# Order of the key-score and position-score matmuls in the tensor engine's per-batch slot loop, and the hand-over from the prologue to it

A Trainium2 kernel in raw Bass, reviewed for correctness before it was run.

## The reference

~~~python
import numpy as np
import jax
import jax.numpy as jnp
def _softmax(x, axis=-1):
    return jax.nn.softmax(x, axis=axis)
def _gelu(x):
    return jax.nn.gelu(x, approximate=True)
def _silu(x):
    return jax.nn.silu(x)
def _sigmoid(x):
    return jax.nn.sigmoid(x)
def _layernorm(x, axis=-1, eps=1e-05):
    m = jnp.mean(x, axis=axis, keepdims=True)
    v = jnp.var(x, axis=axis, keepdims=True)
    return (x - m) / jnp.sqrt(v + eps)
def _scatter_add(tgt, idx, src, axis=0):
    return tgt.at[idx].add(src)
def _segment_sum(src, seg, n):
    return jax.ops.segment_sum(src, seg, n)
kernel_name = 'mk_early_fusion_embed_d1_tok_img512_r4_3cd7f2'
def setup_inputs(seed: int=0):
    np.random.seed(seed)
    _w = jnp.asarray
    def _rec_inputs():
        import jax
        import jax.numpy as jnp
        _rk = jax.random.key(seed)
        x = -0.000356955 + 1 * jax.random.normal(jax.random.fold_in(_rk, 1), (8, 3, 224, 224), jnp.float32)
        x_txt = jax.random.randint(jax.random.fold_in(_rk, 51), (8, 512), 0, 12564, jnp.int32)
        return (x, x_txt)
    x, x_txt = _rec_inputs()
    def _L0_tok_setup():
        import jax, jax.numpy as jnp
        import numpy as np
        key = jax.random.key(seed)
        k1, k2, k3 = jax.random.split(key, 3)
        B, C, H, W = (128, 3, 224, 224)
        E, p = (128, 16)
        K = C * p * p
        img = jax.random.normal(k1, (B, C, H, W), dtype=jnp.float32)
        w = jax.random.normal(k2, (E, K), dtype=jnp.float32) * (1.0 / np.sqrt(K))
        b = jax.random.normal(k3, (E,), dtype=jnp.float32)
        return {'img': img, 'w': w, 'b': b, 'patch_size': p}
    _L0_tok_all = _L0_tok_setup()
    _L0_tok_in = {k: v for k, v in _L0_tok_all.items() if k in ('w', 'b')}
    del _L0_tok_all
    def _L0_txt_setup():
        import jax, jax.numpy as jnp
        import numpy as np
        VOCAB = 50257
        D_MODEL = 128
        B, S = (4, 1024)
        key = jax.random.key(seed)
        k_ids, k_w = jax.random.split(key)
        token_ids = jax.random.randint(k_ids, (B, S), 0, VOCAB, dtype=jnp.int64 if jax.config.jax_enable_x64 else jnp.int32)
        w = jax.random.truncated_normal(k_w, -3.0, 3.0, (VOCAB, D_MODEL), dtype=jnp.float32)
        return {'token_ids': token_ids, 'w': w}
    _L0_txt_all = _L0_txt_setup()
    _L0_txt_in = {k: v for k, v in _L0_txt_all.items() if k in ('w',)}
    del _L0_txt_all
    def _L0_attn_setup():
        import jax, jax.numpy as jnp
        import numpy as np
        DIM = 128
        HEADS = 8
        HEAD_DIM = DIM // HEADS
        def sinusoidal_pe(length, d_model):
            pos = jnp.arange(length, dtype=jnp.float32)[:, None]
            div = jnp.exp(jnp.arange(0, d_model, 2, dtype=jnp.float32) * (-jnp.log(jnp.float32(10000.0)) / d_model))
            ang = pos * div
            return jnp.stack([jnp.sin(ang), jnp.cos(ang)], axis=-1).reshape(length, d_model)
        def relative_shift(pos_score):
            B, H, N, M = pos_score.shape
            padded = jnp.pad(pos_score, ((0, 0), (0, 0), (0, 0), (1, 0)))
            padded = padded.reshape(B, H, M + 1, N)
            return padded[:, :, 1:].reshape(B, H, N, M)
        key = jax.random.key(seed)
        ks = jax.random.split(key, 7)
        B, N = (8, 256)
        s = lambda fan: 1.0 / np.sqrt(fan)
        x = jax.random.normal(ks[0], (B, N, DIM), dtype=jnp.float32)
        Wqkv = jax.random.normal(ks[1], (DIM, 3 * DIM), dtype=jnp.float32) * s(DIM)
        Wpos = jax.random.normal(ks[2], (DIM, DIM), dtype=jnp.float32) * s(DIM)
        xav = np.sqrt(6.0 / (HEADS + HEAD_DIM))
        u_bias = jax.random.uniform(ks[3], (HEADS, HEAD_DIM), dtype=jnp.float32, minval=-xav, maxval=xav)
        v_bias = jax.random.uniform(ks[4], (HEADS, HEAD_DIM), dtype=jnp.float32, minval=-xav, maxval=xav)
        Wproj = jax.random.normal(ks[5], (DIM, DIM), dtype=jnp.float32) * s(DIM)
        bproj = jax.random.normal(ks[6], (DIM,), dtype=jnp.float32) * 0.01
        return {'x': x, 'Wqkv': Wqkv, 'Wpos': Wpos, 'u_bias': u_bias, 'v_bias': v_bias, 'Wproj': Wproj, 'bproj': bproj}
    _L0_attn_all = _L0_attn_setup()
    _L0_attn_in = {k: v for k, v in _L0_attn_all.items() if k in ('Wqkv', 'Wpos', 'u_bias', 'v_bias', 'Wproj', 'bproj')}
    del _L0_attn_all
    def _L0_ffn_setup():
        import jax, jax.numpy as jnp
        import numpy as np
        def _haar_dwt2(x):
            a = x[:, ::2, ::2]
            b = x[:, ::2, 1::2]
            c = x[:, 1::2, ::2]
            d = x[:, 1::2, 1::2]
            ll = (a + b + c + d) * 0.5
            lh = (a + b - c - d) * 0.5
            hl = (a - b + c - d) * 0.5
            hh = (a - b - c + d) * 0.5
            return (ll, lh, hl, hh)
        def _haar_idwt2(ll, lh, hl, hh):
            a = (ll + lh + hl + hh) * 0.5
            b = (ll + lh - hl - hh) * 0.5
            c = (ll - lh + hl - hh) * 0.5
            d = (ll - lh - hl + hh) * 0.5
            B, H2, W2 = ll.shape
            out = jnp.zeros((B, 2 * H2, 2 * W2), ll.dtype)
            out = out.at[:, ::2, ::2].set(a)
            out = out.at[:, ::2, 1::2].set(b)
            out = out.at[:, 1::2, ::2].set(c)
            out = out.at[:, 1::2, 1::2].set(d)
            return out
        def _interp_linear_last(x, m):
            n = x.shape[-1]
            pos = jnp.linspace(0.0, 1.0, m, dtype=x.dtype) * (n - 1)
            i0 = jnp.clip(jnp.floor(pos).astype(jnp.int32), 0, n - 2)
            w = pos - i0.astype(x.dtype)
            return x[..., i0] * (1.0 - w) + x[..., i0 + 1] * w
        key = jax.random.key(seed)
        k0, k1, k2 = jax.random.split(key, 3)
        b, f, c, hidden = (128, 64, 128, 512)
        x = jax.random.normal(k0, (b, f, c), dtype=jnp.float32)
        fc1_w = jax.random.normal(k1, (hidden, c), dtype=jnp.float32) * 0.02
        fc1_b = jnp.zeros((hidden,), dtype=jnp.float32)
        fc2_w = jax.random.normal(k2, (c // 2, hidden), dtype=jnp.float32) * 0.02
        fc2_b = jnp.zeros((c // 2,), dtype=jnp.float32)
        return {'x': x, 'fc1_w': fc1_w, 'fc1_b': fc1_b, 'fc2_w': fc2_w, 'fc2_b': fc2_b}
    _L0_ffn_all = _L0_ffn_setup()
    _L0_ffn_in = {k: v for k, v in _L0_ffn_all.items() if k in ('fc1_w', 'fc1_b', 'fc2_w', 'fc2_b')}
    del _L0_ffn_all
    return {'x': x, 'x_txt': x_txt, 'L0_tok_w': _L0_tok_in['w'], 'L0_tok_b': _L0_tok_in['b'], 'L0_txt_w': _L0_txt_in['w'], 'L0_attn_Wqkv': _L0_attn_in['Wqkv'], 'L0_attn_Wpos': _L0_attn_in['Wpos'], 'L0_attn_u_bias': _L0_attn_in['u_bias'], 'L0_attn_v_bias': _L0_attn_in['v_bias'], 'L0_attn_Wproj': _L0_attn_in['Wproj'], 'L0_attn_bproj': _L0_attn_in['bproj'], 'L0_ffn_fc1_w': _L0_ffn_in['fc1_w'], 'L0_ffn_fc1_b': _L0_ffn_in['fc1_b'], 'L0_ffn_fc2_w': _L0_ffn_in['fc2_w'], 'L0_ffn_fc2_b': _L0_ffn_in['fc2_b']}
def reference(x, x_txt, L0_tok_w, L0_tok_b, L0_txt_w, L0_attn_Wqkv, L0_attn_Wpos, L0_attn_u_bias, L0_attn_v_bias, L0_attn_Wproj, L0_attn_bproj, L0_ffn_fc1_w, L0_ffn_fc1_b, L0_ffn_fc2_w, L0_ffn_fc2_b):
    import jax
    import jax.numpy as jnp
    def _L0_tok_ref(img, w, b, patch_size):
        import jax, jax.numpy as jnp
        import numpy as np
        B, C, H, W = img.shape
        p = patch_size
        Hp, Wp = (H // p, W // p)
        S = Hp * Wp
        patches = img.reshape(B, C, Hp, p, Wp, p)
        patches = patches.transpose(0, 2, 4, 1, 3, 5).reshape(B, S, C * p * p)
        out = jnp.einsum('bsk,ek->bse', patches, w) + b
        return out
    def _L0_txt_ref(token_ids, w):
        import jax, jax.numpy as jnp
        import numpy as np
        VOCAB = 50257
        D_MODEL = 128
        B, S = (4, 1024)
        return jnp.take(w, token_ids, axis=0)
    def _L0_attn_ref(x, Wqkv, Wpos, u_bias, v_bias, Wproj, bproj):
        import jax, jax.numpy as jnp
        import numpy as np
        DIM = 128
        HEADS = 8
        HEAD_DIM = DIM // HEADS
        def sinusoidal_pe(length, d_model):
            pos = jnp.arange(length, dtype=jnp.float32)[:, None]
            div = jnp.exp(jnp.arange(0, d_model, 2, dtype=jnp.float32) * (-jnp.log(jnp.float32(10000.0)) / d_model))
            ang = pos * div
            return jnp.stack([jnp.sin(ang), jnp.cos(ang)], axis=-1).reshape(length, d_model)
        def relative_shift(pos_score):
            B, H, N, M = pos_score.shape
            padded = jnp.pad(pos_score, ((0, 0), (0, 0), (0, 0), (1, 0)))
            padded = padded.reshape(B, H, M + 1, N)
            return padded[:, :, 1:].reshape(B, H, N, M)
        B, N, C = x.shape
        scale = HEAD_DIM ** (-0.5)
        qkv = (x @ Wqkv).reshape(B, N, 3, HEADS, HEAD_DIM)
        q = qkv[:, :, 0].transpose(0, 2, 1, 3)
        k = qkv[:, :, 1].transpose(0, 2, 1, 3)
        v = qkv[:, :, 2].transpose(0, 2, 1, 3)
        pe = sinusoidal_pe(N, C)
        p = (pe @ Wpos).reshape(N, HEADS, HEAD_DIM)
        content = jnp.einsum('bhnd,bhmd->bhnm', q + u_bias[None, :, None, :], k)
        pos_score = jnp.einsum('bhnd,mhd->bhnm', q + v_bias[None, :, None, :], p)
        pos_score = relative_shift(pos_score)
        attn = jax.nn.softmax((pos_score + content) * scale, axis=-1)
        out = jnp.einsum('bhnm,bhmd->bhnd', attn, v).transpose(0, 2, 1, 3).reshape(B, N, C)
        return out @ Wproj + bproj
    def _L0_ffn_ref(x, fc1_w, fc1_b, fc2_w, fc2_b):
        import jax, jax.numpy as jnp
        import numpy as np
        def _haar_dwt2(x):
            a = x[:, ::2, ::2]
            b = x[:, ::2, 1::2]
            c = x[:, 1::2, ::2]
            d = x[:, 1::2, 1::2]
            ll = (a + b + c + d) * 0.5
            lh = (a + b - c - d) * 0.5
            hl = (a - b + c - d) * 0.5
            hh = (a - b - c + d) * 0.5
            return (ll, lh, hl, hh)
        def _haar_idwt2(ll, lh, hl, hh):
            a = (ll + lh + hl + hh) * 0.5
            b = (ll + lh - hl - hh) * 0.5
            c = (ll - lh + hl - hh) * 0.5
            d = (ll - lh - hl + hh) * 0.5
            B, H2, W2 = ll.shape
            out = jnp.zeros((B, 2 * H2, 2 * W2), ll.dtype)
            out = out.at[:, ::2, ::2].set(a)
            out = out.at[:, ::2, 1::2].set(b)
            out = out.at[:, 1::2, ::2].set(c)
            out = out.at[:, 1::2, 1::2].set(d)
            return out
        def _interp_linear_last(x, m):
            n = x.shape[-1]
            pos = jnp.linspace(0.0, 1.0, m, dtype=x.dtype) * (n - 1)
            i0 = jnp.clip(jnp.floor(pos).astype(jnp.int32), 0, n - 2)
            w = pos - i0.astype(x.dtype)
            return x[..., i0] * (1.0 - w) + x[..., i0 + 1] * w
        b, f, c = x.shape
        ll, lh, hl, hh = _haar_dwt2(x)
        ll_up = _interp_linear_last(ll, c)
        h = jax.nn.gelu(jnp.einsum('bfc,hc->bfh', ll_up, fc1_w) + fc1_b, approximate=False)
        ll_new = jnp.einsum('bfh,oh->bfo', h, fc2_w) + fc2_b
        return _haar_idwt2(ll_new, lh, hl, hh)
    h = _L0_tok_ref(x, L0_tok_w, L0_tok_b, 16)
    h = jnp.concatenate([h, _L0_txt_ref(x_txt, L0_txt_w)], axis=1)
    h = h + _L0_attn_ref(_layernorm(h, axis=-1), L0_attn_Wqkv, L0_attn_Wpos, L0_attn_u_bias, L0_attn_v_bias, L0_attn_Wproj, L0_attn_bproj)
    h = h + _L0_ffn_ref(_layernorm(h, axis=-1), L0_ffn_fc1_w, L0_ffn_fc1_b, L0_ffn_fc2_w, L0_ffn_fc2_b)
    return h
_drawn_inputs = setup_inputs
def setup_inputs(seed=0):
    import zlib
    import numpy as np
    out = dict(_drawn_inputs(seed))
    spreads = {'L0_ffn_fc1_b': (0.0, 0.8), 'L0_ffn_fc2_b': (0.0, 0.284)}
    factors = {'L0_attn_v_bias': 3.536,
     'L0_attn_bproj': 6.121,
     'L0_ffn_fc1_w': 4.712,
     'L0_ffn_fc2_w': 3.995}
    for name, (base, spread) in spreads.items():
        noise = np.random.default_rng([zlib.crc32(name.encode()), seed]).standard_normal(out[name].shape)
        drawn = base * np.exp(spread * noise) if base else spread * noise
        out[name] = jnp.asarray(drawn.astype(out[name].dtype))
    for name, factor in factors.items():
        out[name] = (out[name] * factor).astype(out[name].dtype)
    return out
~~~

## The kernel before

This version passed the check below.

Parts that the change does not touch are left out, as marked.

~~~python
from contextlib import ExitStack
import concourse.bass as bass
from concourse import mybir
F32 = mybir.dt.float32
BF16 = mybir.dt.bfloat16
I32 = mybir.dt.int32
ALU = mybir.AluOpType
ACT = mybir.ActivationFunctionType
AXIS_X = mybir.AxisListType.X
BATCH = 8
CH = 128
HEADS = 8
DH = CH // HEADS
IMG = 196
TXT = 512
SEQ = IMG + TXT
TILES = 6
TP = SEQ // TILES
HALF = SEQ // 2
KP = 6
HID = 512
LOW = CH // 2
EPS = 1e-5
SCALE = DH**-0.5
GROUP = 4
ROWS = 120
STEPS = 6
SLOTS = 6
Q_PARTS = (0, 0, 0, 1, 1, 2)
K_PARTS = (0, 1, 2, 0, 1, 0)
PACKED = SLOTS * DH
EXTRA = 3
VW = 32
UNITS = HEADS // GROUP
# ... lines 35 to 55 left out
SIDE = {"emb": 1, "emb_turn": 2, "norm_turn": 2, "proj": 4, "v": 2, "heads": 3, "back": 2, "out": 2,
        "low": 1, "fc1": 4, "fc2": 1}
HALF_TILES = TILES // 2
CHUNKS = HID // 128
LOWS = TILES // 2
SPLITS = (0, 1)
SPLIT_Q, SPLIT_K = SPLITS
SLOTS_U = STEPS * GROUP
SLOTS_B = UNITS * SLOTS_U
HALF_Q = STEPS // 2 * ROWS
STEPS_B = UNITS * STEPS
THIRD = 2 * GROUP
THIRDS_U = SLOTS_U // THIRD
THIRDS_B = UNITS * THIRDS_U
LEAD = 20
LAG = 2
PV_FROM = 2
COLS = 2 * ROWS
PAIR = 2
RAW_RING = 4
PAIRS_B = SLOTS_B // PAIR
SHIFT_RING = 3
EARLY_EMB, EARLY_TURN, EARLY_SQUARE = 4, 6, 14
FIN_STEPS = 8
PRESETS = RAW_RING + 2 * UNITS
AT_PROJ = (4, 5, 27, 29)
AT_HEADS = (9, 10, 11)
AT_BACK = (13, 14)
AT_OUT = (16, 17)
AT_LOW = 26
AT_FC1 = (28, 30, 32, 33)
AT_EMB = (34, 35)
AT_EMB_TURN = (36, 37)
AT_FC2 = (38, 39, 40, 41, 42, 43)
AT_V = (44, 45)
AT_NORM_TURN = (46, 47)
AT_FIRST = (6, 29)
AT_REST = (7, 30)
AT_SECOND = (8, 31)
AT_LAST = (9, 32)
AT_FIN_MEAN, AT_FIN_SQUARE, AT_FIN_VAR, AT_FIN_LOW = 18, 20, 22, 25
AT_GELU = 34
AT_MEAN, AT_SQUARE, AT_VAR = 38, 40, 42
# ... lines 99 to 103 left out
def layer(nc, io, out):
    dram = {name: nc.dram_tensor("scratch_" + name, shape, dt, kind="Internal").ap() for name, shape, dt in (
        ("raw", (UNITS, GROUP, SEQ * (SEQ + 1)), F32),
    )}
    with ExitStack() as ctx:
        def sb(name, shape, dt=F32):
            return ctx.enter_context(nc.sbuf_tensor("s_" + name, shape, dt))
        def psum(name, shape, dt=F32):
            return ctx.enter_context(nc.psum_tensor(name, shape, dt))
        def sem(name):
            return ctx.enter_context(nc.semaphore(name))
# ... lines 115 to 194 left out
        pos_scored = sem("pos_scored")
        pos_read = sem("pos_read")
        key_scored = sem("key_scored")
        summed = sem("summed")
# ... lines 199 to 387 left out
            center(1)
            normalize(1)
            pool.wait_ge(finish_consts_in, 16 * 7)
            def batch(b):
                before, next_, after = exists(b - 1), exists(b + 1), exists(b + 2)
                if before:
                    add_bias(b - 1)
                move_h(b)
                if next_:
                    keep_h(b + 1)
                if after:
                    gather(b + 2)
                spread_v(b, 1)
                if before:
                    fin_center(b - 1)
                    fin_normalize(b - 1)
                if after:
                    center(b + 2)
                    normalize(b + 2)
                if before:
                    store_result(b - 1)
                if next_:
                    spread_v(b + 1, 0)
            batch(0)
            with pool.Fori(1, BATCH - 2) as b:
                batch(b)
            batch(BATCH - 2)
            batch(BATCH - 1)
            add_bias(BATCH - 1)
            fin_center(BATCH - 1)
            fin_normalize(BATCH - 1)
            store_result(BATCH - 1)
        @block.tensor
        def _(pe):
            side = {"emptied": None}
            def fill(job, b, i=0, bank=None):
                if bank is not None:
                    return bank
                if side["emptied"] is not None:
                    pe.wait_ge(*side["emptied"])
                side["emptied"] = (emptied[job], reached(job, b, i))
                return ps_side[:]
            def embed(b, half):
                if half == 0:
                    fill("emb", b)
                    pe.wait_ge(patches_in, count(b, 16, 16))
                for c in range(half * KP // 2, (half + 1) * KP // 2):
                    last = pe.matmul(ps_side[:, 0:IMG], tok_w[:, c, :], patches[:, c, :],
                                     start=(c == 0), stop=(c == KP - 1))
                if half == 1:
                    last.then_inc(filled["emb"], 1)
            def turn_embedding(b, a):
                fill("emb_turn", b, a)
                pe.wait_ge(emptied["emb"], reached("emb", b))
                alone(pe)
                for i in range(3):
                    j = 3 * a + i
                    n = (IMG - j + TILES - 1) // TILES
                    last = pe.transpose(three(CH)[0:n, i, :], emb_t[:, j:IMG:TILES], ident[:])
                last.then_inc(filled["emb_turn"], 1)
            def turn_normed(b, a):
                fill("norm_turn", b, a)
                pe.wait_ge(normed_ok, count(b, 1, 1))
                for i in range(3):
                    last = pe.transpose(three(TP)[:, i, :], normed[:, 3 * a + i, :], ident[0:TP, 0:TP])
                last.then_inc(filled["norm_turn"], 1)
            def project(b, i):
                fill("proj", b, i)
                pe.wait_ge(emptied["norm_turn"], reached("norm_turn", b, 1))
                m, a = i // 2, i % 2
                pe.matmul(ps_side[:, 0:HALF], w_qkv[:, m * CH:(m + 1) * CH],
                          normed_t[:, a * HALF:(a + 1) * HALF], start=True, stop=True).then_inc(filled["proj"], 1)
            def project_v(b, a):
                fill("v", b, a)
                pe.wait_ge(emptied["norm_turn"], reached("norm_turn", b, 1))
                for i in range(3):
                    last = pe.matmul(three(CH)[0:TP, i, :], normed_t[:, 3 * a + i:SEQ:TILES],
                                     w_qkv[:, 2 * CH:3 * CH], start=True, stop=True)
                last.then_inc(filled["v"], 1)
            def turn_heads(b, c, bank=None):
                bank = fill("heads", b, c, bank)
                pe.wait_ge(out_read, count(b, THIRDS_B, THIRDS_B))
                for i in range(2):
                    for g in range(UNITS):
                        at = (i * UNITS + g) * 128
                        last = pe.transpose(bank[0:TP, at:at + 128], out_t[g][:, 2 * c + i:SEQ:TILES], ident[:])
                last.then_inc(filled["heads"], 1)
            def turn_back(b, a, bank=None):
                bank = fill("back", b, a, bank)
                pe.wait_ge(emptied["heads"], reached("heads", b, 2))
                for i in range(3):
                    last = pe.transpose(three(TP, bank)[:, i, :], heads[:, 3 * a + i, :], ident[0:TP, 0:TP])
                last.then_inc(filled["back"], 1)
            def project_out(b, a, bank=None):
                bank = fill("out", b, a, bank)
                pe.wait_ge(emptied["back"], reached("back", b, 1))
                for i in range(3):
                    last = pe.matmul(three(CH, bank)[0:TP, i, :], heads_n[:, 3 * a + i, :], w_proj[:],
                                     start=True, stop=True)
                last.then_inc(filled["out"], 1)
            def turn_low(b, bank=None):
                bank = fill("low", b, 0, bank)
                pe.wait_ge(low_ok, count(b, 1, 1))
                alone(pe)
                for s in range(LOWS):
                    last = pe.transpose(bank[0:LOW, s * TP:(s + 1) * TP], low[:, s, :], ident[0:TP, 0:TP])
                last.then_inc(filled["low"], 1)
            def widen(b, c, bank=None):
                bank = fill("fc1", b, c, bank)
                pe.wait_ge(emptied["low"], reached("low", b))
                pe.matmul(bank[:, 0:LOWS * TP], w_up[:, c * 128:(c + 1) * 128], low_t[:],
                          start=True, stop=True).then_inc(filled["fc1"], 1)
            def narrow(b, i):
                s, half = i // 2, i % 2
                if i == 0:
                    fill("fc2", b)
                    pe.wait_ge(activated, count(b, 1, 1))
                for c in range(half * CHUNKS // 2, (half + 1) * CHUNKS // 2):
                    last = pe.matmul(ps_side[0:TP, s * LOW:(s + 1) * LOW], hidden[:, c, s * TP:(s + 1) * TP],
                                     fc2_t[:, c, :], start=(c == 0), stop=(c == CHUNKS - 1))
                if i == 2 * LOWS - 1:
                    last.then_inc(filled["fc2"], 1)
            def score_positions(b, n, bank=ps_pos, before=0):
                g, t, hh = n // SLOTS_U % UNITS, n // GROUP % STEPS, n % GROUP
                if t in (0, STEPS // 2) and hh == 0:
                    pe.wait_ge(q_in[g][t // (STEPS // 2)], count(b, 16 * SLOTS, 16 * SLOTS * (n // SLOTS_B + 1)))
                if (used := count(b, SLOTS_B, n - before)) is not None:
                    pe.wait_ge(pos_read, used)
                rows = rows_of(t)
                for a in range(2):
                    last = pe.matmul(bank[0:rows, a, 0:HALF], q_pack[g][:, hh, t * ROWS:t * ROWS + rows],
                                     pos_pack[:, g * GROUP + hh, a * HALF:(a + 1) * HALF], start=True, stop=True)
                last.then_inc(pos_scored, 1)
            def score_keys(b, n):
                g, t, hh = n // SLOTS_U, n // GROUP % STEPS, n % GROUP
                if t == 0 and hh == 0:
                    pe.wait_ge(k_in[g], count(b, 16 * SLOTS, 16 * SLOTS))
                if (used := count(b, SLOTS_B, n)) is not None:
                    pe.wait_ge(summed, used)
                rows = rows_of(t)
                for a in range(2):
                    last = pe.matmul(ps_key[0:rows, a, 0:HALF], q_pack[g][0:PACKED, hh, t * ROWS:t * ROWS + rows],
                                     k_pack[g][:, hh, a * HALF:(a + 1) * HALF], start=True, stop=True)
                last.then_inc(key_scored, 1)
            def turn(b, n):
                t, hh = n // GROUP % STEPS, n % GROUP
                rows = rows_of(t)
                pe.wait_ge(lowered, count(b, SLOTS_B, n + 1))
                if (used := count(b, SLOTS_B, n)) is not None:
                    pe.wait_ge(expd, used)
                for j in range(TILES):
                    last = pe.transpose(tiles3(ps_turn, ROWS)[0:TP, j // 3, j % 3, 0:rows],
                                        shifted[n // GROUP % SHIFT_RING][0:rows, hh, j:SEQ:TILES],
                                        ident[0:rows, 0:rows])
                last.then_inc(turned, 1)
            def weigh(b, m, j):
                u = m // THIRDS_U
                cols_ = rows_of(m * 2 % STEPS) + rows_of(m * 2 % STEPS + 1)
                if j == 0:
                    pe.wait_ge(expd, count(b, SLOTS_B, THIRD * (m + 1)))
                    if (used := count(b, THIRDS_B, m)) is not None:
                        pe.wait_ge(out_read, used)
                    pe.wait_ge(v_spread, count(b, UNITS, u + 1))
                for hh in range(GROUP):
                    last = pe.matmul(ps_out[hh * VW:(hh + 1) * VW, 0:cols_], v_ones[u % UNITS][:, j, hh, :],
                                     probs_t[m % 2][0:TP, hh, j, 0:cols_], start=(j == 0), stop=(j == TILES - 1))
                if j == TILES - 1:
                    last.then_inc(weighed, 1)
            def tail(b, n):
                if exists(b, n - LAG, SLOTS_B):
                    turn(b, n - LAG)
                j = n % THIRD - PV_FROM
                if 0 <= j < TILES and exists(b, n - THIRD, SLOTS_B):
                    weigh(b, n // THIRD - 1, j)
            def side_jobs(b, n):
                before, next_, after = exists(b - 1), exists(b + 1), exists(b + 2)
                if next_ and n in AT_PROJ:
                    project(b + 1, AT_PROJ.index(n))
                if before and n in AT_HEADS:
                    turn_heads(b - 1, AT_HEADS.index(n))
                if before and n in AT_BACK:
                    turn_back(b - 1, AT_BACK.index(n))
                if before and n in AT_OUT:
                    project_out(b - 1, AT_OUT.index(n))
                if after and n in AT_EMB:
                    embed(b + 2, AT_EMB.index(n))
                if after and n in AT_EMB_TURN:
                    turn_embedding(b + 2, AT_EMB_TURN.index(n))
                if before and n == AT_LOW:
                    turn_low(b - 1)
                if before and n in AT_FC1:
                    widen(b - 1, AT_FC1.index(n))
                if before and n in AT_FC2:
                    narrow(b - 1, AT_FC2.index(n))
                if next_ and n in AT_V:
                    project_v(b + 1, AT_V.index(n))
                if after and n in AT_NORM_TURN:
                    turn_normed(b + 2, AT_NORM_TURN.index(n))
            def batch(b):
                for n in range(SLOTS_B):
                    if exists(b, n + LEAD, SLOTS_B):
                        score_positions(b, n + LEAD)
                    score_keys(b, n)
                    tail(b, n)
                    side_jobs(b, n)
            pe.wait_ge(consts_in, 16 * 3)
            for half in range(2):
                embed(0, half)
            pe.wait_ge(more_consts_in, 16 * 5)
            for a in range(2):
                last = pe.matmul(ps_pos[:, a, 0:HALF], w_pos, pe_t[:, a * HALF:(a + 1) * HALF],
                                 start=True, stop=True)
            last.then_inc(pos_projected, 1)
            for a in range(2):
                turn_embedding(0, a)
            pe.wait_ge(no_bias, 1)
            pe.wait_ge(first_part, 1)
            for a in range(2):
                last = pe.matmul(ps_turn[0:HEADS, a, 0:HALF], v_less_u, rest[:, a * HALF:(a + 1) * HALF],
                                 start=True, stop=True)
            last.then_inc(bias_made, 1)
            pe.wait_ge(finish_consts_in, 16 * 7)
            pe.matmul(ps_key[0:LOW, 0, :], interp_t, fc1_t, start=True, stop=True).then_inc(up_done, 1)
            for a in range(2):
                turn_normed(0, a)
            for i in range(4):
                project(0, i)
            for a in range(2):
                project_v(0, a)
            pe.wait_ge(pos_in, 16 * (UNITS * SLOTS + EXTRA))
            pe.wait_ge(presets, PRESETS)
            pe.wait_ge(up_ok, 1)
            for n in range(LEAD):
                score_positions(0, n, (ps_pos, ps_key)[n % 2], before=1)
                if n in (EARLY_EMB, EARLY_EMB + 1):
                    embed(1, n - EARLY_EMB)
                if n in (EARLY_TURN, EARLY_TURN + 1):
                    turn_embedding(1, n - EARLY_TURN)
                if n >= LEAD - 2:
                    turn_normed(1, n - LEAD + 2)
            batch(0)
            with pe.Fori(1, BATCH - 2) as b:
                side["emptied"] = (emptied["norm_turn"], reached("norm_turn", b + 1, 1))
                batch(b)
            side["emptied"] = (emptied["norm_turn"], reached("norm_turn", BATCH - 1, 1))
            batch(BATCH - 2)
            batch(BATCH - 1)
            last_b = BATCH - 1
            for n in range(SLOTS_B, SLOTS_B + THIRD):
                tail(last_b, n)
            pe.wait_ge(summed, BATCH * SLOTS_B)
            for c in range(3):
                turn_heads(last_b, c, free[c])
            for a in range(2):
                turn_back(last_b, a, free[(3, 0)[a]])
            for a in range(2):
                project_out(last_b, a, free[1 + a])
            turn_low(last_b, free[3])
            for c in range(CHUNKS):
                widen(last_b, c, free[c])
            for c in range(CHUNKS):
                pe.wait_ge(activated, last_b + c + 1)
                for s in range(LOWS):
                    last = pe.matmul(free_fc2[s][0:TP, 0:LOW], hidden[:, c, s * TP:(s + 1) * TP],
                                     fc2_t[:, c, :], start=(c == 0), stop=(c == CHUNKS - 1))
            last.then_inc(filled["fc2"], 1)
        @block.scalar
        def _(act):
            def bias_embedding(b):
                act.wait_ge(filled["emb"], reached("emb", b))
                if (used := reached("emb_turn", b - 1, 1)) is not None:
                    act.wait_ge(filled["emb_turn"], used)
                act.activation(emb_t[:], ps_side[:, 0:IMG], ACT.Identity,
                               bias=cols[:, 0:1]).then_inc(emptied["emb"], 1)
            def square(b):
                act.wait_ge(centered_ok, count(b, 1, 1))
                act.activation(squares, normed, ACT.Square).then_inc(squared, 1)
            def take_normed(b, a):
                act.wait_ge(filled["norm_turn"], reached("norm_turn", b, a))
                if (used := count(b, 4, 0)) is not None:
                    act.wait_ge(filled["proj"], used)
                if (used := count(b, 2, 0)) is not None:
                    act.wait_ge(filled["v"], used)
                act.activation(normed_t[:].rearrange("c (p a b) -> c a b p", a=2, b=3)[:, a], three(TP),
                               ACT.Copy).then_inc(emptied["norm_turn"], 1)
            def take_projection(b, i):
                act.wait_ge(filled["proj"], reached("proj", b, i))
                if i == 0:
                    act.wait_ge(filled["norm_turn"], reached("norm_turn", b, 1))
                if i == 2:
                    if (used := count(b, 1, -1)) is not None:
                        act.wait_ge(fin_normed, used)
                m, a = i // 2, i % 2
                act.activation((q_x, k_x)[m][:, a * HALF:(a + 1) * HALF], ps_side[:, 0:HALF],
                               ACT.Copy).then_inc(emptied["proj"], 1)
            def first(b, t):
                if (used := count(b, 16 * SLOTS, 0)) is not None:
                    for packed in (q_in[0] + q_in[1], k_in)[t]:
                        act.wait_ge(packed, used)
                elif t == SPLIT_K:
                    act.wait_ge(pos_in, 16 * (UNITS * SLOTS + EXTRA))
                act.wait_ge(emptied["proj"], reached("proj", b, (1, 3)[t]))
                act.activation(parts[t][:, 0, :], (q_x, k_x)[t], ACT.Identity, bias=(cols[:, 1:2], 0.0)[t]
                               ).then_inc(first_part, 1)
            def second(b, t):
                act.wait_ge(rest_ok, count(b, 2, 1 + t + 1))
                act.activation(parts[t][:, 1, :], rest, ACT.Copy).then_inc(second_part, 1)
            def take_v(b, a):
                act.wait_ge(filled["v"], reached("v", b, a))
                if (used := count(b, UNITS, 0)) is not None:
                    act.wait_ge(v_spread, used)
                act.activation(v_rows[:, 3 * a:3 * a + 3, :], three(CH)[0:TP], ACT.Copy
                               ).then_inc(emptied["v"], 1)
            def take_back(b, a, bank=None):
                act.wait_ge(filled["back"], reached("back", b, a))
                act.activation(heads_n[:, 3 * a:3 * a + 3, :], three(TP, bank), ACT.Copy
                               ).then_inc(emptied["back"], 1)
            def fin_square(b):
                act.wait_ge(fin_centered, count(b, 1, 1))
                if exists(b + 2):
                    act.wait_ge(rest_ok, count(b, 2, 1 + 5))
                act.activation(normed, heads, ACT.Square).then_inc(fin_squared, 1)
            def take_low(b, bank=ps_side):
                act.wait_ge(filled["low"], reached("low", b))
                act.activation(low_t[:], bank[0:LOW, 0:LOWS * TP], ACT.Copy).then_inc(emptied["low"], 1)
            def gelu(b):
                act.wait_ge(emptied["fc1"], reached("fc1", b, 3))
                act.activation(hidden[:], hidden[:], ACT.Gelu).then_inc(activated, 1)
            def read_positions(b, n, bank=ps_pos):
                w, t, hh = n // PAIR, n // GROUP % STEPS, n % PAIR
                if hh == 0:
                    if (used := count(b, 16 * PAIRS_B // RAW_RING, 16 * (w // RAW_RING))) is not None:
                        act.wait_ge(raw_stored[w % RAW_RING], used)
                act.wait_ge(pos_scored, count(b, SLOTS_B, n + 1))
                rows = rows_of(t)
                act.activation(raw[w % RAW_RING][0:rows, hh, 1:SEQ + 1].rearrange("p (a n) -> p a n", a=2),
                               bank[0:rows, :, 0:HALF], ACT.Copy).then_inc(pos_read, 1)
            def store_raw(b, w):
                g, t, half = w // (2 * STEPS) % UNITS, w // 2 % STEPS, w % 2
                rows = dram["raw"][g].rearrange("h (n w) -> n h w", w=SEQ + 1)[t * ROWS:t * ROWS + rows_of(t)]
                act.wait_ge(pos_read, count(b, SLOTS_B, PAIR * (w + 1)))
                alone(act)
                act.dma_start(rows[:, PAIR * half:PAIR * (half + 1)], raw[w % RAW_RING][0:rows_of(t)]
                              ).then_inc(raw_stored[w % RAW_RING], 16)
            def exponentials(b, n):
                m, t, hh = n // THIRD, n // GROUP % STEPS, n % GROUP
                rows = rows_of(t)
                act.wait_ge(turned, count(b, SLOTS_B, n + 1))
                if n % THIRD == 0:
                    if (used := count(b, THIRDS_B, m - 1)) is not None:
                        act.wait_ge(weighed, used)
                at = t % 2 * ROWS
                act.activation(probs_t[m % 2][0:TP, hh, :, at:at + rows].rearrange("p (a b) n -> p a b n", a=2),
                               tiles3(ps_turn, ROWS)[0:TP, :, :, 0:rows], ACT.Exp, scale=SCALE).then_inc(expd, 1)
            def read_out(b, m):
                g, k = m // THIRDS_U % UNITS, m * 2 % STEPS
                cols_ = rows_of(k) + rows_of(k + 1)
                act.wait_ge(weighed, count(b, THIRDS_B, m + 1))
                if k == 0:
                    if (used := count(b, 3, 3 * (m // THIRDS_B))) is not None:
                        act.wait_ge(filled["heads"], used)
                act.activation(out_t[g][:, k * ROWS:k * ROWS + cols_], ps_out[:, 0:cols_],
                               ACT.Copy).then_inc(out_read, 1)
            def tail(b, n):
                if exists(b, n - LAG, SLOTS_B):
                    exponentials(b, n - LAG)
                if n % THIRD == 0 and exists(b, n - 2 * THIRD, SLOTS_B):
                    read_out(b, n // THIRD - 2)
            def side_jobs(b, n):
                before, next_, after = exists(b - 1), exists(b + 1), exists(b + 2)
                if next_ and n in AT_PROJ:
                    take_projection(b + 1, AT_PROJ.index(n))
                if next_ and n in AT_FIRST:
                    first(b + 1, AT_FIRST.index(n))
                if next_ and n in AT_SECOND:
                    second(b + 1, AT_SECOND.index(n))
                if before and n in AT_BACK:
                    take_back(b - 1, AT_BACK.index(n))
                if next_ and n in AT_V:
                    take_v(b + 1, AT_V.index(n))
                if after and n == AT_EMB[-1]:
                    bias_embedding(b + 2)
                if before and n == AT_FIN_SQUARE:
                    fin_square(b - 1)
                if before and n == AT_LOW:
                    take_low(b - 1)
                if after and n == AT_SQUARE:
                    square(b + 2)
                if before and n == AT_GELU:
                    gelu(b - 1)
                if after and n in AT_NORM_TURN:
                    take_normed(b + 2, AT_NORM_TURN.index(n))
            def batch(b):
                for n in range(SLOTS_B):
                    if exists(b, n + LEAD, SLOTS_B):
                        read_positions(b, n + LEAD)
                    tail(b, n)
                    if n % PAIR == PAIR - 1 and exists(b, n + LEAD, SLOTS_B):
                        store_raw(b, (n + LEAD) // PAIR)
                    side_jobs(b, n)
            act.wait_ge(consts_in, 16 * 3)
            bias_embedding(0)
            act.wait_ge(pos_projected, 1)
            pos_x = rest.rearrange("c (a n) -> c a n", a=2)
            act.activation(parts[1][:, 0, :].rearrange("c (a n) -> c a n", a=2), ps_pos[:, :, 0:HALF],
                           ACT.Copy)
            act.activation(pos_x, ps_pos[:, :, 0:HALF], ACT.Copy).then_inc(first_part, 1)
            act.wait_ge(rest_ok, 1)
            act.activation(parts[1][:, 1, :], pos_rest, ACT.Copy).then_inc(second_part, 1)
            act.wait_ge(bias_made, 1)
            act.activation(bias_x.rearrange("c (a n) -> c a n", a=2), ps_turn[0:HEADS, :, 0:HALF], ACT.Copy)
            act.activation(bias_parts[:, 0, :].rearrange("c (a n) -> c a n", a=2), ps_turn[0:HEADS, :, 0:HALF],
                           ACT.Copy).then_inc(bias_parted, 1)
            square(0)
            act.wait_ge(up_done, 1)
            act.activation(w_up[:], ps_key[0:LOW, 0, :], ACT.Copy, scale=0.5).then_inc(up_ok, 1)
            for a in range(2):
                take_normed(0, a)
            for i in range(2):
                take_projection(0, i)
            first(0, SPLIT_Q)
            second(0, SPLIT_Q)
            for i in range(2, 4):
                take_projection(0, i)
            first(0, SPLIT_K)
            second(0, SPLIT_K)
            for a in range(2):
                take_v(0, a)
            act.wait_ge(presets, PRESETS)
            for n in range(LEAD):
                read_positions(0, n, (ps_pos, ps_key)[n % 2])
                if n % PAIR == PAIR - 1:
                    store_raw(0, n // PAIR)
                if n == EARLY_EMB + 1:
                    bias_embedding(1)
                if n == EARLY_SQUARE:
                    square(1)
                if n >= LEAD - 2:
                    take_normed(1, n - LEAD + 2)
            batch(0)
            with act.Fori(1, BATCH - 2) as b:
# ... lines 829 to 1053 left out
def kernel(**inputs):
# ... lines 1055 to 1088 left out
    io = {name: nc.dram_tensor(name, a.shape, mybir.dt.from_np(a.dtype), kind="ExternalInput").ap()
          for name, a in arrays.items()}
    out = nc.dram_tensor("out", (BATCH, SEQ, CH), F32, kind="ExternalOutput").ap()
# ... lines 1092 to 1094 left out
~~~

## The change

Each slot of the batch loop should issue its key scores first, so that the engine adding content and position scores gets its input earlier and does not queue behind a position matmul that is needed twenty slots later. The prologue borrows `ps_key` as a second bank for the first `LEAD` position scores. The tensor engine therefore waits for all of those reads before it enters `batch(0)`, and the first key score finds its bank free.

~~~diff
--- before.py
+++ after.py
@@ -584,11 +584,11 @@
                 if after and n in AT_NORM_TURN:
                     turn_normed(b + 2, AT_NORM_TURN.index(n))
             def batch(b):
                 for n in range(SLOTS_B):
+                    score_keys(b, n)
                     if exists(b, n + LEAD, SLOTS_B):
                         score_positions(b, n + LEAD)
-                    score_keys(b, n)
                     tail(b, n)
                     side_jobs(b, n)
             pe.wait_ge(consts_in, 16 * 3)
             for half in range(2):
@@ -624,8 +624,9 @@
                 if n in (EARLY_TURN, EARLY_TURN + 1):
                     turn_embedding(1, n - EARLY_TURN)
                 if n >= LEAD - 2:
                     turn_normed(1, n - LEAD + 2)
+            pe.wait_ge(pos_read, LEAD)
             batch(0)
             with pe.Fori(1, BATCH - 2) as b:
                 side["emptied"] = (emptied["norm_turn"], reached("norm_turn", b + 1, 1))
                 batch(b)
~~~

## The check

The check is the build for the chip, then a run in the instruction-level simulator with its race detector on. The run must end, and the outputs must be finite and agree with the reference within bounds. The ways it can end:

A. it passes
B. a data race: two accesses to the same memory (SBUF, PSUM or DRAM) that nothing orders, a PSUM bank conflict among them
C. a semaphore race: a wait that different increments can meet, or an increment or clear that is not ordered with a wait and can change what the wait sees
D. deadlock or hang: instructions wait on each other for ever, whether the build finds the cycle, the simulator stops, or the run times out
E. NaN or inf turns up in an output or on the way
F. wrong values: finite, but they differ from the reference by more than the check allows
G. a read of memory that was never written or still holds another tile's data, or an access out of bounds
H. the build refuses the kernel: no space, an operand or instruction that the hardware rules do not allow, or a check of the builder such as low-precision accumulation
I. the chip stops the program with an error

## The review, before the run

Only the tensor queue changes. Slot n now runs `score_keys(b, n)`, `score_positions(b, n + LEAD)`, `tail`, `side_jobs`. The operands, shapes and flags of every matmul stay the same, and no increment is added or removed.

**`ps_key` at the hand-over (highest risk).**
- The prologue writes `(ps_pos, ps_key)[n % 2]`, so slot 19 lands in `ps_key` and ScalarE reads it there.
- `score_keys(0, 0)` has no useful `summed` wait, because `count(b, SLOTS_B, n)` is zero there.
- Formerly `score_positions(0, 20)` came first, and its wait for `pos_read` at 20 protected the bank.
- The new `pe.wait_ge(pos_read, LEAD)` asks for the same 20. `read_positions` adds one per slot in order on one engine, so 20 means that slot 19 has been read.
- Without this wait, TensorE would write a bank while ScalarE reads it, which the Trainium skill's PSUM page lists as a collision error.

**Can that wait hang?**
- ScalarE reaches `read_positions(0, 19)` after `take_normed(1, 0)`. That needs `turn_normed(1, 0)`, which TensorE issues at n = 18, before the wait.
- `raw_stored` for pair 9 needs only the store of pair 5, which ScalarE issued earlier.
- The old code blocked on the same value right after the same prologue.

**`ps_key` in steady state.** Slot n waits `summed` ≥ 48b + n, so slot n−1 has been consumed. No later position score uses this bank, so batches 1 to 7 need no extra wait.

**`ps_pos`.** `score_positions` at n + 20 still waits `pos_read` ≥ 48b + n + 20. Slot 20 follows slot 18 in this bank, and the value 20 covers slot 18.

**Deadlock through the new order (least trusted place).**
- Position slot n + 20 now waits behind `summed` ≥ n, which is the sum of slot n−1. The question is whether that sum needs position slot n + 20.
- The relative shift of row i reads raw rows i and i+1, so step T needs raw steps T and T+1. Those are slots up to 4T+7, at most n+6 for slot n−1. They were scored about fourteen iterations earlier.
- `SHIFT_RING` is 3, so loading step T needs the turns of step T−3. The last of them is slot 4T−9, turned at iteration 4T−7, well before the sum.
- On ScalarE, iteration n begins with `read_positions(n + 20)`, and that now follows the key score. Its `exponentials(n - LAG)` already depended on `turn`, which always came after `score_keys(n)`. Only the read itself gains a dependency.
- In slots 0 and 1 of batch 0 there is no tail. Pair 10, stored at n = 1, belongs to step 5, which the first sums do not need.
- `score_keys(b, 0)` also waits `k_in[0]`. Its parts are made in the prologue, or at slots 29 to 32 of the previous batch, so they do not depend on position slot 20.

**Operands of the key matmuls.** The `q_in` wait sits in `score_positions`. Key slot n uses a `q_pack` half whose position slot ran twenty iterations earlier, and for n < 20 that was in the prologue or the previous batch. `k_in` is waited on directly.

**Refilling `q_pack` and `k_pack`.** The packing queue is not shown. A `key_scored` count now implies position slot n + 19 instead of n + 20. The slots of the half being replaced ended about twenty earlier, so this is harmless.

**DRAM `raw` reuse.** A store for batch b+1 follows the same `summed` waits as before, through `turned` in the `tail` ahead of it, so it is ordered as strongly as before against the older loads.

**Implicit orderings.** A `key_scored` increment now carries one fewer ScalarE read. A vector job two slots after a ScalarE side job, relying on that chain alone, would lose its order. The visible pairs have their own semaphores: `first_part`, `second_part`, `fin_squared`, `squared`. The vector code is hidden, so a small doubt remains.

**Loop edges.** Slot 47 ends with position slot 19 of the next batch, and the next trip starts with keys 0 after `summed` ≥ 48(b+1). In the last batch `exists` drops the positions, and the epilogue waits `summed` at 384 as before.

**Numerics and reads.** The arithmetic and the `start`/`stop` flags are unchanged, and no new region is read.

A 91%, B 4%, C 1%, D 3%, E 0%, F 0.5%, G 0.5%, H 0%, I 0%.

Forecast: A

## The result

The version passed the check.

## An earlier try

An earlier version of this change failed with a data race:

~~~text
PsumBankConflict: PSUM bank conflict (core 0): PE WRITE(ps_key) and the earlier Activation READ(ps_key) both use PSUM bank 2, partitions 0-31, and nothing orders them: the earlier instruction is Activation instruction #52 and engine PE is only synchronized with Activation instructions through #51. Two engines may not access one 2048-byte PSUM bank within the same 32-partition quadrant at the same time, reads included and whether or not their bytes overlap (here partitions 0-119 on Activation and 0-119 on PE): the bank is one single-ported RAM per partition and the hardware does not arbitrate. On trn2 the NEFF runs to completion and NRT reports TRAINIUM_NC_ERROR_TYPE_PSUM_COLLISION (NRT_EXEC_COMPLETED_WITH_ERR, code 1004), a colliding read can return corrupted data and a colliding Activation or DVE write is mostly dropped; measured for every pairing of a PE write, an Activation read or write and a DVE read or write in one block, clean across quadrants and across banks. Order the two with a semaphore wait, or put them on different banks. (neuron-cc's scheduler fences such pairs, in a pass concourse does not run; Tile serializes the accesses to each PSUM bank.)
[cut]
~~~

From that version to this one:

~~~diff
--- before.py
+++ after.py
@@ -619,18 +619,19 @@
             pe.wait_ge(up_ok, 1)
             for n in range(LEAD):
                 score_positions(0, n, (ps_pos, ps_key)[n % 2], before=1)
                 if n in (EARLY_EMB, EARLY_EMB + 1):
                     embed(1, n - EARLY_EMB)
                 if n in (EARLY_TURN, EARLY_TURN + 1):
                     turn_embedding(1, n - EARLY_TURN)
                 if n >= LEAD - 2:
                     turn_normed(1, n - LEAD + 2)
+            pe.wait_ge(pos_read, LEAD)
             batch(0)
             with pe.Fori(1, BATCH - 2) as b:
                 side["emptied"] = (emptied["norm_turn"], reached("norm_turn", b + 1, 1))
                 batch(b)
             side["emptied"] = (emptied["norm_turn"], reached("norm_turn", BATCH - 1, 1))
             batch(BATCH - 2)
             batch(BATCH - 1)
             last_b = BATCH - 1
             for n in range(SLOTS_B, SLOTS_B + THIRD):
~~~

## Which parts matter

Each of these was run through the same check:

- the change without its part at lines 588 to 590 (from `if exists(b, n + LEAD, SLOTS_B):`) of the kernel before: passed the check
- the change without its part at lines 628 to 628 (from `batch(0)`) of the kernel before: failed with a data race ("PsumBankConflict: PSUM bank conflict (core 0): PE WRITE(ps_key) and the earlier Activation READ(ps_key) both use PSUM bank 2, partitions 0-31, and nothing orders them: the earlier instruction is Activation instruction #52 and engine PE is only synchronized with Activation instructions through #51. Two engines may not access one 2048-byte PSUM bank within the same 32-partition quadrant at the same time, reads included and whether or not their bytes overlap (here partitions 0-119 on Activation and 0-119 on PE): the bank is one single-ported RAM per partiti")

## Why

The change does two things. It moves `score_keys(b, n)` ahead of `score_positions(b, n + LEAD)` in every slot, and it adds `pe.wait_ge(pos_read, LEAD)` between the prologue and `batch(0)`. The runs show that the first fails the check without the second and passes with it.

**The hand-over of `ps_key`.** The prologue alternates banks with `(ps_pos, ps_key)[n % 2]`, so position slot 19 goes into `ps_key` and ScalarE reads it there. The prologue's own waits use `before=1`, so at slot 19 TensorE has asked for only 18 reads. `turn_normed(1, 1)` adds a little: its `fill` waits on `emptied["norm_turn"]`, which ScalarE raises in `take_normed(1, 0)`, after it has read slot 18. The read of slot 19 comes next on ScalarE, and nothing in TensorE's prologue waits for it.

In the old order the first instruction of `batch(0)` was position slot 20. Its `pe.wait_ge(pos_read, used)` with 20 covered that read, although it was written for `ps_pos`. `score_keys(0, 0)` waits only on `k_in[0]` and, for reuse of the bank, at most on `summed`. `summed` counts later sums and knows nothing of borrowed position scores. Once the key score moved to the front, no wait ahead of it covered the read of slot 19.

The earlier try had the new order without the wait and failed with `PE WRITE(ps_key) and the earlier Activation READ(ps_key)`. The run that drops the wait from the present change fails in the same way.

The tool's numbers fit. Counting activations and DMA issues from one, 20 precede ScalarE's prologue loop. Before slot 19 the loop adds 19 reads, 9 stores, one `bias_embedding`, one `square` and one `take_normed`. That makes 51, so the read of slot 19 is #52 and `take_normed(1, 0)` is #51. This assumes that `alone(act)`, whose body is left out, adds nothing to the count.

**What the added wait does.** Each `read_positions` ends in `.then_inc(pos_read, 1)` on one in-order engine, so 20 means that slots 0 to 19 have been read. `LEAD - 1` would leave #52 uncovered (not run).

**No hang from it.** In code order TensorE issues `score_positions(0, 19)` and both `turn_normed(1, ...)` calls before the wait. ScalarE's `read_positions(0, 19)` needs that score, the first of those two calls (through `take_normed(1, 0)`) and earlier work such as older raw stores; the code shown has it need nothing after the wait. Placed before the prologue loop, the wait would hang: TensorE would wait for reads of scores that it issues only afterwards (not run).

**Later batches.** Inside the batches `ps_key` holds key scores alone. `pe.wait_ge(summed, used)` orders slot n after the sum of slot n−1, also across trips of the `Fori`. `ps_pos` keeps its `pos_read` wait inside `score_positions`.

**The lead.** Position slot n + 20 now sits behind the sum of slot n−1. By the relative shift that sum needs raw slots up to n + 6 at most, scored at least 14 slots earlier, so the new order closes no cycle on this path; the vector code is left out, and the run did end.

**The other part alone.** The old order with the added wait passed. The wait is harmless there: the old code asked for 20 at nearly the same point.

The evidence does not show whether the new order is faster. The vector engine's code is left out, so its side rests on the passing run.

## On a chip

The check ran in the simulator, and no run on a chip is shown. The Trainium skill's page "PSUM — Partial Sum Buffer" says that the hardware does not arbitrate such a bank conflict and that an increment attached to an engine instruction fires on its completion, which is how `pos_read` is raised. Whether the new order saves time on a chip rests on nothing shown.

## The review in hindsight

The review was right, and the deciding step was this: "Formerly `score_positions(0, 20)` came first, and its wait for `pos_read` at 20 protected the bank." It traced slot 19 to `ps_key`, saw that `summed` could not guard it, and matched the new wait's 20 against the reads. It also said what the bank would suffer without the wait; the earlier try and the run with that part left out show that nothing then ordered the write and the read.

The hang check followed ScalarE back through `take_normed(1, 0)` to `turn_normed(1, 0)`, which TensorE issues before the wait. The check of the lead put numbers on the slots that a sum needs.

One small point: "`count(b, SLOTS_B, n)` is zero there" names a value of a helper whose body is left out. The visible test `is not None` leaves open that no wait is emitted at all; the conclusion is the same either way.

## What to carry to other kernels

When two instructions on one engine change places, list the waits that the former first one carried and ask which later instructions lived off them. A wait written for one bank can be the only guard of another, above all where a prologue borrows a bank that the steady loop uses differently. At such a hand-over, work out the count that covers the last borrowed read, and check that everything that read needs from the waiting engine is issued before the wait. The Trainium skill's PSUM page asks for guarding by bank and quadrant, reads included.
